# Moving group 0's last FFN tile (hidden transpose and output product) ahead of group 1's FFN, with the work-bank order and PE warm-up matmuls rearranged

A Trainium2 kernel in raw Bass, reviewed for correctness before it was run.

## The reference

~~~python
import numpy as np
import jax
import jax.numpy as jnp
def _softmax(x, axis=-1):
    return jax.nn.softmax(x, axis=axis)
def _gelu(x):
    return jax.nn.gelu(x, approximate=True)
def _silu(x):
    return jax.nn.silu(x)
def _sigmoid(x):
    return jax.nn.sigmoid(x)
def _layernorm(x, axis=-1, eps=1e-05):
    m = jnp.mean(x, axis=axis, keepdims=True)
    v = jnp.var(x, axis=axis, keepdims=True)
    return (x - m) / jnp.sqrt(v + eps)
def _scatter_add(tgt, idx, src, axis=0):
    return tgt.at[idx].add(src)
def _segment_sum(src, seg, n):
    return jax.ops.segment_sum(src, seg, n)
kernel_name = 'mk_xattn_ffn_d1_seqx_r8_34cb50'
def setup_inputs(seed: int=0):
    np.random.seed(seed)
    _w = jnp.asarray
    def _rec_inputs():
        import jax
        import jax.numpy as jnp
        _rk = jax.random.key(seed)
        x = 4.136e-05 + 0.9999 * jax.random.normal(jax.random.fold_in(_rk, 1), (4, 256, 256), jnp.float32)
        _lenS = 256 - jax.random.randint(jax.random.fold_in(_rk, 7), (4,), 0, max(1, 256 // 4) + 1, jnp.int32)
        _lenS2 = 256 - jax.random.randint(jax.random.fold_in(_rk, 8), (4,), 0, max(1, 256 // 4) + 1, jnp.int32)
        _ctx_1024P = jax.random.normal(jax.random.fold_in(_rk, 11), (4, 16, 128), jnp.float32)
        _ctx_1024c = jax.random.dirichlet(jax.random.fold_in(_rk, 511), 0.3 * jnp.ones((16,), jnp.float32), (4, 256))
        _ctx_1024t = jnp.einsum('bsk,bkd->bsd', _ctx_1024c, _ctx_1024P)
        _ctx_1024t = _ctx_1024t * jax.lax.rsqrt(jnp.mean(jnp.square(_ctx_1024t)) + 1e-12) * 0.953939
        ctx_1024 = -0.000292821 + 1.00034 * (_ctx_1024t + 0.3 * jax.random.normal(jax.random.fold_in(_rk, 611), (4, 256, 128), jnp.float32))
        return (x, ctx_1024)
    x, ctx_1024 = _rec_inputs()
    def _L0_xattn_setup():
        import jax, jax.numpy as jnp
        import numpy as np
        import math
        B, L, DM = (2, 256, 128)
        DS, DC, EXP = (16, 4, 2)
        DI = EXP * DM
        DR = math.ceil(DM / 16)
        DT_MIN, DT_MAX, DT_FLOOR = (0.001, 0.1, 0.0001)
        def _ssm_forward(hidden_states, z, in_proj_w, conv_w, conv_b, x_proj_w, dt_proj_w, dt_proj_b, A_log, D):
            b = hidden_states.shape[0]
            x = jnp.einsum('ed,bld->bel', in_proj_w, hidden_states)
            xp = jnp.pad(x, ((0, 0), (0, 0), (DC - 1, 0)))
            xc = jax.lax.conv_general_dilated(xp, conv_w[:, None, :], window_strides=(1,), padding='VALID', dimension_numbers=('NCH', 'OIH', 'NCH'), feature_group_count=DI)
            u = jax.nn.silu(xc + conv_b[None, :, None])
            x_dbl = jnp.einsum('ke,bel->bkl', x_proj_w, u)
            dt_lo = x_dbl[:, :DR]
            Bm = x_dbl[:, DR:DR + DS]
            Cm = x_dbl[:, DR + DS:]
            delta = jax.nn.softplus(jnp.einsum('er,brl->bel', dt_proj_w, dt_lo) + dt_proj_b[None, :, None])
            A = -jnp.exp(A_log)
            def step(state, xs):
                d_t, B_t, C_t, u_t = xs
                dA = jnp.exp(d_t[..., None] * A)
                state = state * dA + (d_t * u_t)[..., None] * B_t[:, None, :]
                y_t = jnp.einsum('ben,bn->be', state, C_t)
                return (state, y_t)
            xs = (jnp.moveaxis(delta, -1, 0), jnp.moveaxis(Bm, -1, 0), jnp.moveaxis(Cm, -1, 0), jnp.moveaxis(u, -1, 0))
            state0 = jnp.zeros((b, DI, DS), delta.dtype)
            _, ys = jax.lax.scan(step, state0, xs)
            y = jnp.moveaxis(ys, 0, -1)
            y = y + D[None, :, None] * u
            y = y * jax.nn.silu(z)
            return jnp.swapaxes(y, 1, 2)
        key = jax.random.key(seed)
        ks = jax.random.split(key, 8)
        hidden_states = jax.random.normal(ks[0], (B, L, DM), jnp.float32)
        z = jax.random.normal(ks[1], (B, DI, L), jnp.float32)
        in_proj_w = jax.random.normal(ks[2], (DI, DM), jnp.float32) * DM ** (-0.5)
        conv_w = jax.random.normal(ks[3], (DI, DC), jnp.float32) * DC ** (-0.5)
        conv_b = jnp.zeros((DI,), jnp.float32)
        x_proj_w = jax.random.normal(ks[4], (DR + 2 * DS, DI), jnp.float32) * DI ** (-0.5)
        dt_std = DR ** (-0.5)
        dt_proj_w = jax.random.uniform(ks[5], (DI, DR), jnp.float32, -dt_std, dt_std)
        dt = jnp.exp(jax.random.uniform(ks[6], (DI,), jnp.float32) * (math.log(DT_MAX) - math.log(DT_MIN)) + math.log(DT_MIN))
        dt = jnp.clip(dt, DT_FLOOR)
        dt_proj_b = dt + jnp.log(-jnp.expm1(-dt))
        A_log = jnp.log(jnp.broadcast_to(jnp.arange(1, DS + 1, dtype=jnp.float32), (DI, DS)))
        D = jnp.ones((DI,), jnp.float32)
        return dict(hidden_states=hidden_states, z=z, in_proj_w=in_proj_w, conv_w=conv_w, conv_b=conv_b, x_proj_w=x_proj_w, dt_proj_w=dt_proj_w, dt_proj_b=dt_proj_b, A_log=A_log, D=D)
    _L0_xattn_all = _L0_xattn_setup()
    _L0_xattn_in = {k: v for k, v in _L0_xattn_all.items() if k in ('in_proj_w', 'conv_w', 'conv_b', 'x_proj_w', 'dt_proj_w', 'dt_proj_b', 'A_log', 'D')}
    del _L0_xattn_all
    def _L0_ffn_setup():
        import jax, jax.numpy as jnp
        import numpy as np
        D_MODEL = 256
        HIDDEN = 4 * D_MODEL
        B, S = (2, 512)
        def bit_linear(x, w, b):
            gamma_x = jnp.clip(jnp.max(jnp.abs(x), axis=-1, keepdims=True), 1e-05, None)
            scale_x = 127.0 / gamma_x
            x_dq = jnp.clip(jnp.round(x * scale_x), -128.0, 127.0) / scale_x
            x_ste = x + jax.lax.stop_gradient(x_dq - x)
            gamma_w = jnp.clip(jnp.mean(jnp.abs(w)), 1e-05, None)
            w_dq = jnp.clip(jnp.round(w / gamma_w), -1.0, 1.0) * gamma_w
            w_ste = w + jax.lax.stop_gradient(w_dq - w)
            return jnp.einsum('bsd,hd->bsh', x_ste, w_ste) + b
        key = jax.random.key(seed)
        ks = jax.random.split(key, 7)
        std = 0.02
        return {'x': jax.random.normal(ks[0], (B, S, D_MODEL), dtype=jnp.float32), 'gate_w': jax.random.normal(ks[1], (HIDDEN, D_MODEL), dtype=jnp.float32) * std, 'gate_b': jnp.zeros((HIDDEN,), dtype=jnp.float32), 'val_w': jax.random.normal(ks[2], (HIDDEN, D_MODEL), dtype=jnp.float32) * std, 'val_b': jnp.zeros((HIDDEN,), dtype=jnp.float32), 'out_w': jax.random.normal(ks[3], (D_MODEL, HIDDEN), dtype=jnp.float32) * std, 'out_b': jnp.zeros((D_MODEL,), dtype=jnp.float32)}
    _L0_ffn_all = _L0_ffn_setup()
    _L0_ffn_in = {k: v for k, v in _L0_ffn_all.items() if k in ('gate_w', 'gate_b', 'val_w', 'val_b', 'out_w', 'out_b')}
    del _L0_ffn_all
    return {'x': x, 'ctx_1024': ctx_1024, 'L0_xattn_in_proj_w': _L0_xattn_in['in_proj_w'], 'L0_xattn_conv_w': _L0_xattn_in['conv_w'], 'L0_xattn_conv_b': _L0_xattn_in['conv_b'], 'L0_xattn_x_proj_w': _L0_xattn_in['x_proj_w'], 'L0_xattn_dt_proj_w': _L0_xattn_in['dt_proj_w'], 'L0_xattn_dt_proj_b': _L0_xattn_in['dt_proj_b'], 'L0_xattn_A_log': _L0_xattn_in['A_log'], 'L0_xattn_D': _L0_xattn_in['D'], 'L0_ffn_gate_w': _L0_ffn_in['gate_w'], 'L0_ffn_gate_b': _L0_ffn_in['gate_b'], 'L0_ffn_val_w': _L0_ffn_in['val_w'], 'L0_ffn_val_b': _L0_ffn_in['val_b'], 'L0_ffn_out_w': _L0_ffn_in['out_w'], 'L0_ffn_out_b': _L0_ffn_in['out_b']}
def reference(x, ctx_1024, L0_xattn_in_proj_w, L0_xattn_conv_w, L0_xattn_conv_b, L0_xattn_x_proj_w, L0_xattn_dt_proj_w, L0_xattn_dt_proj_b, L0_xattn_A_log, L0_xattn_D, L0_ffn_gate_w, L0_ffn_gate_b, L0_ffn_val_w, L0_ffn_val_b, L0_ffn_out_w, L0_ffn_out_b):
    import jax
    import jax.numpy as jnp
    def _L0_xattn_ref(hidden_states, z, in_proj_w, conv_w, conv_b, x_proj_w, dt_proj_w, dt_proj_b, A_log, D):
        import jax, jax.numpy as jnp
        import numpy as np
        import math
        B, L, DM = (2, 256, 128)
        DS, DC, EXP = (16, 4, 2)
        DI = EXP * DM
        DR = math.ceil(DM / 16)
        DT_MIN, DT_MAX, DT_FLOOR = (0.001, 0.1, 0.0001)
        def _ssm_forward(hidden_states, z, in_proj_w, conv_w, conv_b, x_proj_w, dt_proj_w, dt_proj_b, A_log, D):
            b = hidden_states.shape[0]
            x = jnp.einsum('ed,bld->bel', in_proj_w, hidden_states)
            xp = jnp.pad(x, ((0, 0), (0, 0), (DC - 1, 0)))
            xc = jax.lax.conv_general_dilated(xp, conv_w[:, None, :], window_strides=(1,), padding='VALID', dimension_numbers=('NCH', 'OIH', 'NCH'), feature_group_count=DI)
            u = jax.nn.silu(xc + conv_b[None, :, None])
            x_dbl = jnp.einsum('ke,bel->bkl', x_proj_w, u)
            dt_lo = x_dbl[:, :DR]
            Bm = x_dbl[:, DR:DR + DS]
            Cm = x_dbl[:, DR + DS:]
            delta = jax.nn.softplus(jnp.einsum('er,brl->bel', dt_proj_w, dt_lo) + dt_proj_b[None, :, None])
            A = -jnp.exp(A_log)
            def step(state, xs):
                d_t, B_t, C_t, u_t = xs
                dA = jnp.exp(d_t[..., None] * A)
                state = state * dA + (d_t * u_t)[..., None] * B_t[:, None, :]
                y_t = jnp.einsum('ben,bn->be', state, C_t)
                return (state, y_t)
            xs = (jnp.moveaxis(delta, -1, 0), jnp.moveaxis(Bm, -1, 0), jnp.moveaxis(Cm, -1, 0), jnp.moveaxis(u, -1, 0))
            state0 = jnp.zeros((b, DI, DS), delta.dtype)
            _, ys = jax.lax.scan(step, state0, xs)
            y = jnp.moveaxis(ys, 0, -1)
            y = y + D[None, :, None] * u
            y = y * jax.nn.silu(z)
            return jnp.swapaxes(y, 1, 2)
        return _ssm_forward(hidden_states, z, in_proj_w, conv_w, conv_b, x_proj_w, dt_proj_w, dt_proj_b, A_log, D)
    def _L0_ffn_ref(x, gate_w, gate_b, val_w, val_b, out_w, out_b):
        import jax, jax.numpy as jnp
        import numpy as np
        D_MODEL = 256
        HIDDEN = 4 * D_MODEL
        B, S = (2, 512)
        def bit_linear(x, w, b):
            gamma_x = jnp.clip(jnp.max(jnp.abs(x), axis=-1, keepdims=True), 1e-05, None)
            scale_x = 127.0 / gamma_x
            x_dq = jnp.clip(jnp.round(x * scale_x), -128.0, 127.0) / scale_x
            x_ste = x + jax.lax.stop_gradient(x_dq - x)
            gamma_w = jnp.clip(jnp.mean(jnp.abs(w)), 1e-05, None)
            w_dq = jnp.clip(jnp.round(w / gamma_w), -1.0, 1.0) * gamma_w
            w_ste = w + jax.lax.stop_gradient(w_dq - w)
            return jnp.einsum('bsd,hd->bsh', x_ste, w_ste) + b
        gate = jax.nn.silu(bit_linear(x, gate_w, gate_b))
        val = bit_linear(x, val_w, val_b)
        return bit_linear(gate * val, out_w, out_b)
    x = x + _L0_xattn_ref(ctx_1024, _layernorm(x, axis=-1), L0_xattn_in_proj_w, L0_xattn_conv_w, L0_xattn_conv_b, L0_xattn_x_proj_w, L0_xattn_dt_proj_w, L0_xattn_dt_proj_b, L0_xattn_A_log, L0_xattn_D)
    x = x + _L0_ffn_ref(_layernorm(x, axis=-1), L0_ffn_gate_w, L0_ffn_gate_b, L0_ffn_val_w, L0_ffn_val_b, L0_ffn_out_w, L0_ffn_out_b)
    return x
_drawn_inputs = setup_inputs
def setup_inputs(seed=0):
    import zlib
    import numpy as np
    out = dict(_drawn_inputs(seed))
    spreads = {'L0_xattn_conv_b': (0.0, 0.1),
     'L0_xattn_D': (1.0, 0.2),
     'L0_ffn_gate_b': (0.0, 0.8),
     'L0_ffn_val_b': (0.0, 0.8),
     'L0_ffn_out_b': (0.0, 0.1)}
    factors = {'L0_xattn_dt_proj_w': 6.254,
     'L0_ffn_gate_w': 4.974,
     'L0_ffn_val_w': 4.63,
     'L0_ffn_out_w': 4.227}
    for name, (base, spread) in spreads.items():
        noise = np.random.default_rng([zlib.crc32(name.encode()), seed]).standard_normal(out[name].shape)
        drawn = base * np.exp(spread * noise) if base else spread * noise
        out[name] = jnp.asarray(drawn.astype(out[name].dtype))
    for name, factor in factors.items():
        out[name] = (out[name] * factor).astype(out[name].dtype)
    return out
~~~

## The kernel before

This version passed the check below.

Parts that the change does not touch are left out, as marked.

~~~python
from contextlib import ExitStack
import concourse.bass as bass
from concourse import mybir
F32 = mybir.dt.float32
BF16 = mybir.dt.bfloat16
ALU = mybir.AluOpType
ACT = mybir.ActivationFunctionType
AX = mybir.AxisListType
P = 128
B, L, DM, DI = 4, 256, 128, 256
G, BG = 2, 2
EH, LB = DI // P, L // P
NS, DR, TAPS = 16, 8, 4
GT = BG * LB
W = BG * L
HID = 4 * DI
HT = HID // P
BANK = 512
CH = HID // BANK
MAGIC = 12582912.0
EPS = 1e-5
FLOOR = 1e-5
QMAX = 127.0
NDR = 4
ND = 3
NPS = 2
NB = 2
NBB = 3
NST = 3
NWS = 4
UNITS = NS * EH
CROW = P
PARTS = 3
VROW = 32
BROWS = VROW + PARTS * PARTS
PE_Z, ACT_Z, PE_ZLATE = (22, 23), (24, 25, 54, 55), 51
PE_PROJ, ACT_U, ACT_PROJ, ACT_SPLIT = 10, 9, 14, (18, 20)
PE_PRE, ACT_PRE = (15, 16), (17, 19)
POOL_SOFTPLUS = (11, 12, 13, 14)
DVE_SPLIT, DVE_DELTA = (13, 17), 27
ACT_WSUM, PE_WSUM, DVE_WSUM = (0, 2, 6), 12, 15
ACT_ROUND = (21, 23, 27)
PE_ROWS = (26, 27, 28, 29, 30, 31)
ACT_ROWS = (28, 30, 31, 32, 33, 35)
DVE_CLIP = (32, 34, 39)
DVE_GATED, DVE_STATS, DVE_INPUT = 33, 35, 37
POOL_SKIP, POOL_X1, POOL_RSTD, POOL_X1B = 9, 18, 19, 21
ACT_RND, POOL_PARTS = 40, 20
PE_COLS, ACT_COLS = 38, 41
PE_GATE, ACT_GATE = (39, 44, 51, 53), (44, 47, 56, 58)
PE_VAL, DVE_VAL, DVE_VAL2 = (45, 48, 59, 60), (46, 48, 60, 62), (47, 49, 61, 62)
ACT_QUANT, PE_TURN, ACT_TURN = (52, 54, 65, 68), (49, 54, 65), (53, 61, 67)
PE_OUT, DVE_OUT = (50, 58, 67), (51, 60)
POOL_C = (2, 5, 8, 13, 17, 19, 21, 24, 26, 28)
POOL_WAIT, SUM_WAIT = 3, 6
TURNS, WARM = (6, 6), (20, 3)
def on_pool(i):
    return i // EH in POOL_C
def rank(i):
    return sum(on_pool(k) == on_pool(i) for k in range(i))
def sums_at(j):
    return [i for i in range(max(0, j - SUM_WAIT), j)
            if 0 <= i < G * UNITS and j - (i - i % EH if on_pool(i) else i) == (SUM_WAIT if on_pool(i) else 2)]
SUMS = [i for j in range(G * UNITS + SUM_WAIT + 1) for i in sums_at(j)]
def work_tiles():
    first = ["inp", "ctx0", "conv0", "xin", "xproj", "dtw", "xc00", "conv1", "proj0", "pre00", "pre01", "ctx1"]
    scans = ["xc10", "xc11", "proj1", "wsum", "pre10", "pre11", "z0", "z1"]
    scans += [f"w{m}{k}" for m in "gvo" for k in range(4)]
    def tile(g, t, *kinds):
        names = {"gate": [f"gate{g}{t}{c}" for c in range(CH)], "val": [f"val{g}{t}{c}" for c in range(CH)],
                 "turn": [f"gt{g}{t}{k}" for k in range(CH)], "out": [f"out{g}{t}"]}
        return sum((names[kind] for kind in kinds), [])
    scans += ["q00", "q01", "acol00"] + tile(0, 0, "gate") + tile(0, 1, "gate")
    scans += tile(0, 0, "val") + tile(0, 1, "val") + tile(0, 0, "turn", "out") + ["z2", "z3"]
    scans += tile(0, 2, "gate") + tile(0, 3, "gate") + tile(0, 1, "turn", "out")
    scans += tile(0, 2, "val") + tile(0, 3, "val") + tile(0, 2, "turn", "out")
    last = ["q10"]
    for t in range(GT):
        last += tile(1, t, "gate")
        if t == 0:
            last += ["acol10"]
        if t > 1:
            last += tile(1, t - 2, "turn")
        last += tile(1, t, "val")
        if t > 1:
            last += tile(1, t - 2, "out")
        if t == 0:
            last += tile(0, GT - 1, "turn")
        if t == 1:
            last += ["q11", "acol11"] + tile(0, GT - 1, "out")
    for t in range(GT - 2, GT):
        last += tile(1, t, "turn", "out")
    tiles, used = {}, [0] * 8
    for names, banks in ((first, (0, 1, 2, 3)), (scans, (0, 1)), (last, (4, 5, 6, 7, 0, 1))):
        for i, name in enumerate(names):
            bank = banks[i % len(banks)]
            tiles[name] = (bank, used[bank])
            used[bank] += 1
    return tiles
def block_program(nc, x, ctx, in_proj_w, conv_w, conv_b, x_proj_w, dt_proj_w, dt_proj_b, A_log, D,
                  gate_w, gate_b, val_w, val_b, out_w, out_b, out):
    TILE = work_tiles()
    stack = ExitStack()
    with stack:
        def sb(name, shape, dt=F32):
            return stack.enter_context(nc.sbuf_tensor(name, shape, dt))
        def pb(name, shape, dt=F32):
            return stack.enter_context(nc.psum_tensor(name, shape, dt))
        def sem(name):
            return stack.enter_context(nc.semaphore(name))
        ident = sb("ident", [P, P])
        ones = sb("ones", [P, P])
        pick = sb("pick", [CROW, NS], BF16)
        sel = sb("sel", [CROW, NS, P], BF16)
        ctx_in = sb("ctx_in", [P, B * LB, DM])
        x_in = sb("x_in", [P, B * LB, DI])
        inproj = sb("inproj", [P, EH, DM])
        convw = sb("convw", [P, EH, TAPS])
        convb = sb("convb", [P, EH])
        xproj = sb("xproj", [DR + 2 * NS, DI])
        dtw = sb("dtw", [P, EH, DR])
        dtb = sb("dtb", [P, EH])
        alog = sb("alog", [P, EH, NS])
        dskip = sb("dskip", [P, EH])
        wstage = sb("wstage", [P, 3, HT * DI])
        gw = wstage[:, 0].rearrange("p (t d) -> p t d", t=HT)
        vw = wstage[:, 1].rearrange("p (t d) -> p t d", t=HT)
        ow = wstage[:, 2].rearrange("p (t h) -> p t h", t=EH)
        bias_in = sb("bias_in", [P, 2, HID // P])
        obias = sb("obias", [P, DI])
        wtap = sb("wtap", [P, TAPS, EH, DM])
        wtapT = sb("wtapT", [P, TAPS, EH, P])
        inpT = sb("inpT", [P, P])
        ctxT = sb("ctxT", [P, G, BG, L + TAPS - 1])
        xpM = sb("xpM", [P, EH, CROW])
        dtwT = sb("dtwT", [DR, EH, P])
        u = sb("u", [P, G, EH, W])
        proj = sb("proj", [CROW, W])
        cparts = sb("cparts", [CROW, G, W], BF16)
        b_wide = sb("b_wide", [P, NBB, NB, W])
        pre = sb("pre", [P, 2, W])
        mag = sb("mag", [P, 2, W])
        lnw = sb("lnw", [P, 2, W])
        delta = sb("delta", [P, G, EH, W])
        du = sb("du", [P, G, EH, W])
        aneg = sb("aneg", [P, EH, NS])
        skip = sb("skip", [P, G, EH, W])
        drive = sb("drive", [P, NDR, EH, W])
        state = sb("state", [P, NST, W])
        wstate = sb("wstate", [P, NWS, W])
        pool_state = sb("pool_state", [P, NPS, EH, W])
        pool_wstate = sb("pool_wstate", [P, EH, W])
        c_wide = sb("c_wide", [P, 2, W])
        stats = sb("stats", [P, B * LB, 6])
        mv = sb("mv", [P, B * LB, 2])
        nv = sb("nv", [P, 2, B * LB])
        shift = sb("shift", [P, B * LB])
        xhat = sb("xhat", [P, B * LB, DI])
        szT = sb("szT", [P, G, GT, DI])
        wabs = sb("wabs", [P, 4])
        wgam = sb("wgam", [P, 4])
        wrec = sb("wrec", [P, 4])
        ternary = sb("ternary", [P, 3, HT * DI], BF16)
        gwT = ternary[:, 0].rearrange("p (d n) -> p d n", d=2)
        vwT = ternary[:, 1].rearrange("p (d n) -> p d n", d=2)
        owT = ternary[:, 2].rearrange("p (h d) -> p h d", h=HT)
        junk = ternary[:].rearrange("p m n -> p (m n)").bitcast(F32)[:, 0:HT * DI]
        bias_parts = sb("bias_parts", [P, PARTS, 2, HID // P], BF16)
        bias_rows = sb("bias_rows", [BROWS, HID], BF16)
        x1 = xhat[:, 0:GT]
        hn = xhat[:, GT:2 * GT]
        x1b = [ctx_in[:].rearrange("p c d -> p (c d)").rearrange("p (t d) -> p t d", t=GT), x_in[:, 0:GT]]
# ... lines 173 to 190 left out
        bc_rows = nc.dram_tensor("bc_rows", (G * 2 * NS, W), F32, kind="Internal").ap()
        bias_split = nc.dram_tensor("bias_split", (2, PARTS, HID), BF16, kind="Internal").ap()
# ... lines 193 to 478 left out
        def _(act):
# ... lines 480 to 582 left out
            def ffn_scales(g, k):
                c = acol_columns(g, k)
                t = wait_full(act, f"acol{g}{k}")
                release(nc.scalar.activation(acol[:, c], t[0:BROWS, c], ACT.Copy), f"acol{g}{k}")
            def ffn_gate(g, t, func):
                act.wait_ge(s_deq, 1 + (g and 1 + t // LB))
                for c in range(CH):
                    name = f"gate{g}{t}{c}"
                    bank = wait_full(act, name)
                    release(nc.scalar.activation(gv[:, t, c * BANK:(c + 1) * BANK], bank[:], func,
                                                 scale=gam[:, 2, t:t + 1]), name)
            def late_silu(g, t):
                for c in range(CH):
                    wait_read(act, f"gate{g}{t}{c}")
                nc.scalar.activation(gv[:, t], gv[:, t], ACT.Silu).then_inc(s_silu, 1)
            def ffn_quantise(g, t):
                act.wait_ge(s_hscale, GT * g + t + 1)
                for c in range(CH):
                    v = gv[:, t, c * BANK:(c + 1) * BANK]
                    nc.scalar.activation(v, v, ACT.Copy, bias=MAGIC, scale=gam[:, 6, t:t + 1]).then_inc(s_gq, 1)
            def ffn_hidden(g, t):
                for k in range(CH):
                    name = f"gt{g}{t}{k}"
                    bank = wait_full(act, name)
                    release(nc.scalar.activation(gT[:, t % 2, 4 * k:4 * k + 4].rearrange("p h t -> p (h t)"), bank[:],
                                                 ACT.Copy, bias=-MAGIC), name)
            act.wait_ge(s_small, 16 * 4)
            wait_read(act, "xin")
            nc.scalar.activation(u[:, 0, 1], u[:, 0, 1], ACT.Silu, bias=convb[:, 1:2]).then_inc(s_u01, 1)
            t = wait_full(act, "xc00")
            release(nc.scalar.activation(u[:, 0, 0], t[:], ACT.Silu, bias=convb[:, 0:1]), "xc00")
            nc.scalar.preload_act_table_set("natural_log_exp_and_others")
            taps(1)
            projections(0)
            softplus_parts(0, 0)
            softplus_parts(0, 1)
            link(nc.scalar.activation(aneg[:], alog[:], ACT.Exp))
            link(nc.scalar.activation(aneg[:], aneg[:], ACT.Copy, scale=-1.0))
            for i in range(ACT_QUANT[-1] + 1):
                if i < G * UNITS:
                    decays(i)
                if i in ACT_WSUM:
                    weight_sum(ACT_WSUM.index(i))
                if i == ACT_U:
                    channels(1)
                    silu_of_z(0)
                    nc.scalar.preload_act_table_set("natural_log_exp_and_others")
                if i == ACT_PROJ:
                    projections(1)
                if i in ACT_SPLIT:
                    split_c(ACT_SPLIT.index(i))
                if i in ACT_PRE:
                    softplus_parts(1, ACT_PRE.index(i))
                if i in ACT_ROUND:
                    weight_round(ACT_ROUND.index(i))
                if i in ACT_ROWS:
                    for k in range(2):
                        weight_rows(*divmod(2 * ACT_ROWS.index(i) + k, 4))
                if i in ACT_Z:
                    gates(ACT_Z.index(i))
                if i == ACT_RND:
                    for t in range(GT):
                        ffn_round(0, t)
                if i == ACT_COLS:
                    ffn_half(0, 0)
                    ffn_half(0, 1)
                    ffn_scales(0, 0)
                if i in ACT_TURN:
                    ffn_hidden(0, ACT_TURN.index(i))
                if i in ACT_QUANT:
                    ffn_quantise(0, ACT_QUANT.index(i))
                if i in ACT_GATE:
                    t = ACT_GATE.index(i)
                    if t % 2 == 0:
                        ffn_gate(0, t, ACT.Copy)
                    else:
                        late_silu(0, t - 1)
                        ffn_gate(0, t, ACT.Silu)
                        if t == 1:
                            silu_of_z(1)
                        nc.scalar.preload_act_table_set("natural_log_exp_and_others")
            nc.scalar.preload_act_table_set("silu_and_others")
            for t in range(LB):
                ffn_round(1, t)
            ffn_half(1, 0)
            ffn_scales(1, 0)
            for t in range(LB, GT):
                ffn_round(1, t)
            for t in range(GT):
                ffn_gate(1, t, ACT.Silu)
                if t == 0:
                    ffn_hidden(0, GT - 1)
                if t == 1:
                    ffn_half(1, 1)
                    ffn_scales(1, 1)
                if t > 1:
                    ffn_hidden(1, t - 2)
                if t > 0:
                    ffn_quantise(1, t - 1)
            ffn_hidden(1, GT - 2)
            ffn_quantise(1, GT - 1)
            ffn_hidden(1, GT - 1)
        @block.vector
        def _(dve):
            done = [0]
            def link(ins):
                done[0] += 1
                ins.then_inc(s_dve, 1)
                dve.wait_ge(s_dve, done[0])
            def variance(src, t0, t1):
                for t in range(t0, t1):
                    last = nc.vector.bn_stats(stats[:, t], src[:, t])
                link(last)
                for t in range(t0, t1):
                    last = nc.vector.bn_aggr(mv[:, t], stats[:, t])
                last.then_inc(s_var, 1)
            def normalise(dst, src, t0, t1, done):
                for t in range(t0, t1):
                    nc.vector.tensor_scalar(dst[:, t], src[:, t], mv[:, t, 0:1], nv[:, 1, t:t + 1],
                                            ALU.subtract, ALU.mult).then_inc(done, 1)
            for t in decay:
                last = nc.vector.memset(t[:].rearrange("p (b l) -> p b l", b=BG)[:, :, 0:1], 0.0)
            last.then_inc(s_forget, 1)
            dve.wait_ge(s_first, 32)
            def scale_taps(eh):
                for k in range(TAPS):
                    nc.vector.tensor_scalar(wtap[:, k, eh], inproj[:, eh], convw[:, eh, k:k + 1], None,
                                            ALU.mult).then_inc(s_wtap, 1)
            scale_taps(0)
            def context(g):
                t = wait_full(dve, f"ctx{g}")
                release(nc.vector.tensor_copy(ctxT[:, g, :, TAPS - 1:],
                                              t[:].rearrange("p (b l) -> p b l", b=BG)), f"ctx{g}")
            context(0)
            scale_taps(1)
            t = wait_full(dve, "xin").rearrange("p (b l) -> p b l", b=BG)
            v = u[:, 0, 1].rearrange("p (b l) -> p b l", b=BG)
            nc.vector.tensor_scalar(v, t, convw[:, 1, TAPS - 1:TAPS], None, ALU.mult).then_inc(s_conv, 1)
            for s in range(1, TAPS):
                dve.wait_ge(s_conv, s)
                last = nc.vector.scalar_tensor_tensor(v[:, :, s:], t[:, :, :L - s],
                                                      convw[:, 1, TAPS - 1 - s:TAPS - s], v[:, :, s:],
                                                      ALU.mult, ALU.add)
                if s < TAPS - 1:
                    last.then_inc(s_conv, 1)
            release(last, "xin")
            def split_c_high(g):
                wait_read(dve, f"proj{g}")
                dve.wait_ge(s_const, 1)
                link(nc.vector.tensor_copy(cparts[:, g], proj[:]))
                link(nc.vector.tensor_tensor(proj[64:CROW], proj[64:CROW], cparts[64:CROW, g], ALU.subtract))
                link(nc.vector.tensor_copy(cparts[64:CROW, g], proj[64:CROW]))
            def split_c_low(g):
                link(nc.vector.tensor_tensor(proj[96:CROW], proj[96:CROW], cparts[96:CROW, g], ALU.subtract))
                nc.vector.tensor_copy(cparts[96:CROW, g], proj[96:CROW]).then_inc(s_cparts, 1)
            def rest_of_c(step):
                dve.wait_ge(s_chi, step + 1)
                if step == 0:
                    t = wait_full(dve, "proj1")
                    release(nc.vector.tensor_tensor(proj[64:CROW], t[64:CROW], cparts[64:CROW, 1], ALU.subtract),
                            "proj1")
                else:
                    nc.vector.tensor_tensor(proj[96:CROW], proj[96:CROW], cparts[96:CROW, 1],
                                            ALU.subtract).then_inc(s_crest, 1)
            def deltas(g, eh):
                t = du[:, g, eh]
                dve.wait_ge(s_expln, 2 * (EH * g + eh) + 1)
                link(nc.vector.tensor_scalar(t, mag[:, eh], 1.0, -1.0, ALU.add, ALU.add))
                link(nc.vector.tensor_tensor(t, t, mag[:, eh], ALU.subtract))
                wait_read(dve, f"pre{g}{eh}")
                link(nc.vector.tensor_tensor(t, pre[:, eh], t, ALU.subtract))
                dve.wait_ge(s_expln, 2 * (EH * g + eh) + 2)
                link(nc.vector.tensor_tensor(delta[:, g, eh], t, lnw[:, eh], ALU.add))
                nc.vector.tensor_tensor(t, delta[:, g, eh], u[:, g, eh], ALU.mult).then_inc(s_du, 1)
# ... lines 757 to 805 left out
            def scales(row, src, t0, t1, done=None):
                link(nc.vector.tensor_scalar(gam[:, src, t0:t1], gam[:, src, t0:t1], FLOOR, None, ALU.max))
                link(nc.vector.reciprocal(gam[:, row, t0:t1], gam[:, src, t0:t1]))
                last = nc.vector.tensor_scalar(gam[:, row, t0:t1], gam[:, row, t0:t1], QMAX, None, ALU.mult)
                if done is None:
                    link(last)
                else:
                    last.then_inc(done, 1)
            def ffn_input(g, t0, t1, step):
                if g:
                    wait_read(dve, "q01")
                dve.wait_ge(s_rstd, step + 1)
                normalise(hn, x1, t0, t1, s_hn)
                dve.wait_ge(s_hn, GT * g + t1)
                link(nc.vector.tensor_reduce(gam[:, 0, t0:t1], hn[:, t0:t1], axis=AX.X, op=ALU.max,
                                             apply_absolute_value=True))
                scales(1, 0, t0, t1, s_tok)
            def ffn_value(g, t, c):
                name = f"val{g}{t}{c}"
                bank = wait_full(dve, name)
                wait_read(dve, f"gate{g}{t}{c}")
                dve.wait_ge(s_deq, 1 + (g and 1 + t // LB))
                if g == 0 and t % 2 == 0:
                    dve.wait_ge(s_silu, t // 2 + 1)
                v = gv[:, t, c * BANK:(c + 1) * BANK]
                release(nc.vector.scalar_tensor_tensor(v, bank[:], gam[:, 3, t:t + 1], v, ALU.mult, ALU.mult), name)
            def ffn_scale(g, t):
                wait_read(dve, f"val{g}{t}{CH - 1}")
                link(nc.vector.tensor_reduce(gam[:, 5, t:t + 1], gv[:, t], axis=AX.X, op=ALU.max,
                                             apply_absolute_value=True))
                scales(6, 5, t, t + 1)
                nc.vector.tensor_scalar(gam[:, 7, t:t + 1], gam[:, 5, t:t + 1], wgam[:, 2:3], 1.0 / QMAX,
                                        ALU.mult, ALU.mult).then_inc(s_hscale, 1)
            def ffn_output(g, t):
                name = f"out{g}{t}"
                bank = wait_full(dve, name)
                dve.wait_ge(s_x1b, g + 1)
                release(nc.vector.scalar_tensor_tensor(fin[g][:, t], bank[:, 0:DI], gam[:, 7, t:t + 1], x1b[g][:, t],
                                                       ALU.mult, ALU.add), name)
            for g in range(G):
                dve.wait_ge(s_x[g], 16)
            variance(x_in, 0, B * LB)
            split_c_high(0)
            deltas(0, 0)
            deltas(0, 1)
            for i in range(G * UNITS):
                scan(i)
                if i and not on_pool(i - 1):
                    weigh(i - 1)
                if i == 0:
                    split_c_low(0)
                    context(1)
                if i == DVE_WSUM:
                    weight_scales()
                if i in DVE_SPLIT:
                    rest_of_c(DVE_SPLIT.index(i))
                if i == DVE_DELTA:
                    deltas_rest()
                if i in DVE_CLIP:
                    clip_weights(DVE_CLIP.index(i))
                if i == DVE_GATED:
                    gate_and_add(0)
                if i == DVE_STATS:
                    dve.wait_ge(s_x1, 1)
                    variance(x1, 0, GT)
                if i == DVE_INPUT:
                    ffn_input(0, 0, GT, 1)
                if i in DVE_OUT:
                    ffn_output(0, DVE_OUT.index(i))
                if i in DVE_VAL:
                    ffn_value(0, DVE_VAL.index(i), 0)
                if i in DVE_VAL2:
                    ffn_value(0, DVE_VAL2.index(i), 1)
                    ffn_scale(0, DVE_VAL2.index(i))
            weigh(2 * UNITS - 1)
            gate_and_add(1)
            for h in range(BG):
                dve.wait_ge(s_half[h], 1)
                variance(x1, h * LB, (h + 1) * LB)
            for h in range(BG):
                ffn_input(1, h * LB, (h + 1) * LB, 2 + h)
            ffn_output(0, GT - 2)
            for t in range(GT):
                for c in range(CH):
                    ffn_value(1, t, c)
                ffn_scale(1, t)
                if t == 1:
                    ffn_output(0, GT - 1)
                if t > 1:
                    ffn_output(1, t - 2)
            for t in range(GT - 2, GT):
                ffn_output(1, t)
        @block.tensor
        def _(pe):
            filled = [0] * 8
            def work_tile(name):
                bank, k = TILE[name]
                assert k == filled[bank], f"{name} out of order"
                filled[bank] += 1
                if k:
                    pe.wait_ge(read[bank], k)
                return banks[bank]
            def fill(ins, name):
                ins.then_inc(full[TILE[name][0]], 1)
            def turn(dst, src, **flags):
                return nc.tensor.matmul(dst, lhsT=src, rhs=ident[0:src.shape[0], 0:src.shape[0]], start=True,
                                        stop=True, is_transpose=True, **flags)
            def context(g):
                name = f"ctx{g}"
                t = work_tile(name)
                pe.wait_ge(s_ctx[g], 16)
                for k in range(GT):
                    last = turn(t[:, k * P:(k + 1) * P], ctx_in[:, g * GT + k])
                fill(last, name)
            def taps(eh):
                name = f"conv{eh}"
                t = work_tile(name)
                for k in range(TAPS):
                    pe.wait_ge(s_wtap, TAPS * eh + k + 1)
                    last = turn(t[:, k * P:(k + 1) * P], wtap[:, k, eh])
                fill(last, name)
            def idle_turns(k):
                for _ in range(k):
                    turn(cwide[:, 0:P], ident[:])
            pe.wait_ge(s_ident, 1)
            idle_turns(TURNS[0])
            pe.wait_ge(s_first, 32)
            t = work_tile("inp")
            fill(turn(t[:, 0:P], inproj[:, 1]), "inp")
            idle_turns(TURNS[1])
            context(0)
            taps(0)
            t = work_tile("xin")
            wait_read(pe, "inp")
            wait_read(pe, "ctx0")
            fill(nc.tensor.matmul(t[:], lhsT=inpT[:], rhs=ctxT[:, 0, :, TAPS - 1:], start=True, stop=True), "xin")
            pe.wait_ge(s_projw, 32)
            t = work_tile("xproj")
            for eh in range(EH):
                last = turn(t[:, eh * 64:eh * 64 + DR + 2 * NS], xproj[:, eh * P:(eh + 1) * P])
            fill(last, "xproj")
            t = work_tile("dtw")
            for eh in range(EH):
                last = turn(t[0:DR, eh * P:(eh + 1) * P], dtw[:, eh])
            fill(last, "dtw")
            def convolve_tap(g, eh, k):
                name = f"xc{g}{eh}"
                t = banks[TILE[name][0]]
                if k == 0:
                    work_tile(name)
                last = nc.tensor.matmul(t[:], lhsT=wtapT[:, k, eh], rhs=ctxT[:, g, :, k:k + L],
                                        start=k == 0, stop=k == TAPS - 1)
                if k == TAPS - 1:
                    fill(last, name)
            def project(g):
                name = f"proj{g}"
                t = work_tile(name)
                if g == 0:
                    wait_read(pe, "xproj")
                for eh in (1, 0):
                    wait_u(pe, g, eh)
                    last = nc.tensor.matmul(t[0:CROW, :], lhsT=xpM[:, eh], rhs=u[:, g, eh], start=eh == 1,
                                            stop=eh == 0)
                fill(last, name)
            def pre_delta(g, eh):
                name = f"pre{g}{eh}"
                t = work_tile(name)
                wait_read(pe, f"proj{g}")
                if g == 0:
                    wait_read(pe, "dtw")
                fill(nc.tensor.matmul(t[:], lhsT=dtwT[:, eh], rhs=proj[0:DR], start=True, stop=True), name)
            def gates(k):
# ... lines 978 to 981 left out
                for sb_ in range(LB):
                    for lb in range(LB):
                        o = lb * DI + sb_ * P
                        last = turn(t[:, o:o + P], src[:, k % BG * LB + sb_, lb * P:(lb + 1) * P])
                fill(last, name)
            def add_to_y(src, g, eh, start):
# ... lines 988 to 1022 left out
            def weight_rows(m, k):
# ... lines 1024 to 1026 left out
                for b in range(4):
                    if m < 2:
                        src = (gw, vw)[m][:, (k % 2) * 4 + b, (k // 2) * P:(k // 2 + 1) * P]
                    else:
                        src = ow[:, b % 2, (2 * k + b // 2) * P:(2 * k + b // 2 + 1) * P]
                    last = turn(t[:, b * P:(b + 1) * P], src)
                fill(last, name)
            def ffn_half(g, h):
# ... lines 1035 to 1037 left out
                for d in range(2):
                    for k in range(2):
                        o = (d * 2 + k) * P
                        last = turn(t[:, o:o + P], hn[:, 2 * h + k, d * P:(d + 1) * P])
                fill(last, name)
            def ffn_scales(g, h):
# ... lines 1044 to 1047 left out
                for k in range(c.start // P, c.stop // P):
                    last = turn(t[0:BROWS, k * P:(k + 1) * P], apart[:, k, 0:BROWS])
                fill(last, name)
            def ffn_operands(kind, c):
# ... lines 1052 to 1065 left out
            def ffn_product(g, t, c, kind):
# ... lines 1067 to 1070 left out
                    wait_read(pe, f"q{g}{h}")
                    wait_read(pe, f"acol{g}{h}")
                    if g == 0:
                        pe.wait_ge(s_wclip, 1)
                        pe.wait_ge(s_brows, 16 * 2 * PARTS)
                if (g, t, c, kind) == (0, 0, 0, "val"):
                    pe.wait_ge(s_wclip, 2)
                ffn_activations(g, t, c, kind)
                ffn_bias(g, t, c, kind)
            def ffn_hidden(g, t, k):
                name = f"gt{g}{t}{k}"
                bank = work_tile(name)
                pe.wait_ge(s_gq, CH * (GT * g + t) + k + 1)
                for h in range(4):
                    last = turn(bank[:, h * P:(h + 1) * P], gv[:, t, (4 * k + h) * P:(4 * k + h + 1) * P])
                fill(last, name)
            def ffn_output(g, t):
                name = f"out{g}{t}"
                bank = work_tile(name)
                wait_read(pe, f"gt{g}{t}{CH - 1}")
                if g == 0 and t == 0:
                    pe.wait_ge(s_wclip, 3)
                for h in range(HT):
                    last = nc.tensor.matmul(bank[:, 0:DI], lhsT=gT[:, t % 2, h], rhs=owT[:, h], start=h == 0,
                                            stop=h == HT - 1)
                fill(last, name)
            def ffn_products(g, t, kind):
                for c in range(CH):
                    ffn_product(g, t, c, kind)
            def ffn_turn(g, t):
                for k in range(CH):
                    ffn_hidden(g, t, k)
            def warm(k):
                for _ in range(k):
                    nc.tensor.matmul(cwide[:], lhsT=sel[:, 0], rhs=cparts[:, 1], start=True, stop=True)
            pe.wait_ge(s_const, 1)
            wait_read(pe, "conv0")
            for k in range(TAPS):
                convolve_tap(0, 0, k)
            taps(1)
            project(0)
            pre_delta(0, 0)
            pre_delta(0, 1)
            context(1)
            spread_c(0)
            for name in ("pre01", "ctx1"):
                wait_read(pe, name)
            skips(0)
            for i in range(PE_OUT[-1] + 1):
                scan_step(i)
                if i < EH * TAPS:
                    if i == 0:
                        wait_read(pe, "conv1")
                    convolve_tap(1, *divmod(i, TAPS))
                if i in PE_Z:
                    gates(PE_Z.index(i))
                if i == PE_PROJ:
                    project(1)
                if i == PE_WSUM:
                    weight_sum()
                if i in PE_PRE:
                    pre_delta(1, PE_PRE.index(i))
                if i in PE_ROWS:
                    for k in range(2):
                        weight_rows(*divmod(2 * PE_ROWS.index(i) + k, 4))
                if i == PE_COLS:
                    ffn_half(0, 0)
                    ffn_half(0, 1)
                    ffn_scales(0, 0)
                if i in PE_TURN:
                    ffn_turn(0, PE_TURN.index(i))
                if i in PE_OUT:
                    ffn_output(0, PE_OUT.index(i))
                if i == PE_ZLATE:
                    gates(BG)
                    gates(BG + 1)
                if i in PE_GATE:
                    ffn_products(0, PE_GATE.index(i), "gate")
                if i in PE_VAL:
                    ffn_products(0, PE_VAL.index(i), "val")
            wait_weighed(pe, G * UNITS - 1)
            warm(WARM[0])
            ffn_half(1, 0)
            warm(WARM[1])
            for t in range(GT):
                if t == 0:
                    wait_read(pe, "q10")
                    for c in range(CH):
                        ffn_activations(1, 0, c, "gate")
                    ffn_scales(1, 0)
                    for c in range(CH):
                        ffn_activations(1, 0, c, "val")
                    wait_read(pe, "acol10")
                    for kind in ("gate", "val"):
                        for c in range(CH):
                            ffn_bias(1, 0, c, kind)
                    ffn_turn(0, GT - 1)
                    continue
                ffn_products(1, t, "gate")
                if t > 1:
                    ffn_turn(1, t - 2)
                ffn_products(1, t, "val")
                if t == 1:
                    ffn_half(1, 1)
                    ffn_scales(1, 1)
                    ffn_output(0, GT - 1)
                else:
                    ffn_output(1, t - 2)
            for t in range(GT - 2, GT):
                ffn_turn(1, t)
                ffn_output(1, t)
_INS = ["x", "ctx_1024", "L0_xattn_in_proj_w", "L0_xattn_conv_w", "L0_xattn_conv_b", "L0_xattn_x_proj_w",
        "L0_xattn_dt_proj_w", "L0_xattn_dt_proj_b", "L0_xattn_A_log", "L0_xattn_D", "L0_ffn_gate_w",
        "L0_ffn_gate_b", "L0_ffn_val_w", "L0_ffn_val_b", "L0_ffn_out_w", "L0_ffn_out_b"]
def kernel(**inputs):
    import numpy as np
    import concourse.bacc as bacc
    from concourse.bass_utils import run_bass_kernel_spmd
    nc = bacc.Bacc("TRN2", target_bir_lowering=False, num_devices=1)
    arrays, args = {}, []
    for name in _INS:
        a = np.ascontiguousarray(inputs[name])
        arrays[f"in_{name}"] = a
        args.append(nc.dram_tensor(f"in_{name}", a.shape, mybir.dt.from_np(a.dtype), kind="ExternalInput").ap())
    args.append(nc.dram_tensor("out_0", (B, L, DI), F32, kind="ExternalOutput").ap())
    block_program(nc, *args)
    r = run_bass_kernel_spmd(nc, [arrays], core_ids=[0])
    return r.results[0]["out_0"]
~~~

## The change

Between the end of the scan and group 1's quantised activations, the tensor engine had only dummy matmuls to run. The change fills that gap with real work: the hidden transposes and output product of group 0's tile 3 now run right after `wait_weighed(pe, G * UNITS - 1)`. Short warm-up bursts between the steps keep the array clock up. The work-tile list and the ScalarE and VectorE programs are reordered to match, which takes this tile out of group 1's FFN stream.

~~~diff
--- before.py
+++ after.py
@@ -52,9 +52,9 @@
 ACT_QUANT, PE_TURN, ACT_TURN = (52, 54, 65, 68), (49, 54, 65), (53, 61, 67)
 PE_OUT, DVE_OUT = (50, 58, 67), (51, 60)
 POOL_C = (2, 5, 8, 13, 17, 19, 21, 24, 26, 28)
 POOL_WAIT, SUM_WAIT = 3, 6
-TURNS, WARM = (6, 6), (20, 3)
+TURNS, WARM = (6, 6), (3, 4, 4, 2)
 def on_pool(i):
     return i // EH in POOL_C
 def rank(i):
     return sum(on_pool(k) == on_pool(i) for k in range(i))
@@ -73,9 +73,9 @@
     scans += ["q00", "q01", "acol00"] + tile(0, 0, "gate") + tile(0, 1, "gate")
     scans += tile(0, 0, "val") + tile(0, 1, "val") + tile(0, 0, "turn", "out") + ["z2", "z3"]
     scans += tile(0, 2, "gate") + tile(0, 3, "gate") + tile(0, 1, "turn", "out")
     scans += tile(0, 2, "val") + tile(0, 3, "val") + tile(0, 2, "turn", "out")
-    last = ["q10"]
+    last = tile(0, GT - 1, "turn", "out") + ["q10"]
     for t in range(GT):
         last += tile(1, t, "gate")
         if t == 0:
             last += ["acol10"]
@@ -83,12 +83,10 @@
             last += tile(1, t - 2, "turn")
         last += tile(1, t, "val")
         if t > 1:
             last += tile(1, t - 2, "out")
-        if t == 0:
-            last += tile(0, GT - 1, "turn")
         if t == 1:
-            last += ["q11", "acol11"] + tile(0, GT - 1, "out")
+            last += ["q11", "acol11"]
     for t in range(GT - 2, GT):
         last += tile(1, t, "turn", "out")
     tiles, used = {}, [0] * 8
     for names, banks in ((first, (0, 1, 2, 3)), (scans, (0, 1)), (last, (4, 5, 6, 7, 0, 1))):
@@ -661,18 +659,17 @@
                         if t == 1:
                             silu_of_z(1)
                         nc.scalar.preload_act_table_set("natural_log_exp_and_others")
             nc.scalar.preload_act_table_set("silu_and_others")
+            ffn_hidden(0, GT - 1)
             for t in range(LB):
                 ffn_round(1, t)
             ffn_half(1, 0)
             ffn_scales(1, 0)
             for t in range(LB, GT):
                 ffn_round(1, t)
             for t in range(GT):
                 ffn_gate(1, t, ACT.Silu)
-                if t == 0:
-                    ffn_hidden(0, GT - 1)
                 if t == 1:
                     ffn_half(1, 1)
                     ffn_scales(1, 1)
                 if t > 1:
@@ -884,14 +881,13 @@
                 variance(x1, h * LB, (h + 1) * LB)
             for h in range(BG):
                 ffn_input(1, h * LB, (h + 1) * LB, 2 + h)
             ffn_output(0, GT - 2)
+            ffn_output(0, GT - 1)
             for t in range(GT):
                 for c in range(CH):
                     ffn_value(1, t, c)
                 ffn_scale(1, t)
-                if t == 1:
-                    ffn_output(0, GT - 1)
                 if t > 1:
                     ffn_output(1, t - 2)
             for t in range(GT - 2, GT):
                 ffn_output(1, t)
@@ -1149,10 +1145,14 @@
                 if i in PE_VAL:
                     ffn_products(0, PE_VAL.index(i), "val")
             wait_weighed(pe, G * UNITS - 1)
             warm(WARM[0])
+            ffn_turn(0, GT - 1)
+            warm(WARM[1])
+            ffn_output(0, GT - 1)
+            warm(WARM[2])
             ffn_half(1, 0)
-            warm(WARM[1])
+            warm(WARM[3])
             for t in range(GT):
                 if t == 0:
                     wait_read(pe, "q10")
                     for c in range(CH):
@@ -1163,18 +1163,16 @@
                     wait_read(pe, "acol10")
                     for kind in ("gate", "val"):
                         for c in range(CH):
                             ffn_bias(1, 0, c, kind)
-                    ffn_turn(0, GT - 1)
                     continue
                 ffn_products(1, t, "gate")
                 if t > 1:
                     ffn_turn(1, t - 2)
                 ffn_products(1, t, "val")
                 if t == 1:
                     ffn_half(1, 1)
                     ffn_scales(1, 1)
-                    ffn_output(0, GT - 1)
                 else:
                     ffn_output(1, t - 2)
             for t in range(GT - 2, GT):
                 ffn_turn(1, t)
~~~

## The check

The check is the build for the chip, then a run in the instruction-level simulator with its race detector on. The run must end, and the outputs must be finite and agree with the reference within bounds. The ways it can end:

A. it passes
B. a data race: two accesses to the same memory (SBUF, PSUM or DRAM) that nothing orders, a PSUM bank conflict among them
C. a semaphore race: a wait that different increments can meet, or an increment or clear that is not ordered with a wait and can change what the wait sees
D. deadlock or hang: instructions wait on each other for ever, whether the build finds the cycle, the simulator stops, or the run times out
E. NaN or inf turns up in an output or on the way
F. wrong values: finite, but they differ from the reference by more than the check allows
G. a read of memory that was never written or still holds another tile's data, or an access out of bounds
H. the build refuses the kernel: no space, an operand or instruction that the hardware rules do not allow, or a check of the builder such as low-precision accumulation
I. the chip stops the program with an error

## The review, before the run

**Tile order.** `last` now begins gt030, gt031, out03, q10, gate100, gate101, acol10, val100, val101. Over banks (4,5,6,7,0,1) that gives gt030=4, gt031=5, out03=6, q10=7, gate100=0, gate101=1, acol10=4. The PE issues them in this order, through t=1 (gate11x, val11x, q11, acol11) and the later tiles. `assert k == filled[bank]` therefore holds, and the `full`/`read` counts follow from `TILE`.

**Deadlock.** `ffn_turn(0, 3)` waits for `s_gq` up to 8. ScalarE reaches 8 at i=68, inside its loop. Its `ffn_hidden(0, GT - 1)` now comes before any wait on group 1. `ffn_output(0, 3)` on the PE needs only gt031 to be read. VectorE takes out02 and then out03 after `ffn_input(1, …)`, and the PE needs neither to produce q10. No cycle found.

**SBUF reuse.**
- `gT[:, 1]`: out01's matmuls precede gt030 in PE order, and ScalarE waits for that fill. Safe.
- `gv[:, 3]`: read by the transposes before gate130 is filled. Safe.
- `gam[:, 7, 3]`: read by VectorE in `ffn_output(0, 3)` and rewritten by its later `ffn_scale(1, 3)`, with `link` waits on `s_dve` between the two. Safe.
- `fin[0][:, 3]`: written directly after tile 2, which was already stored at this point. Its alias is not shown, so a small doubt remains.

**PSUM banks held by the scan.** The early tiles use banks 0–3 and the scan tiles use 0 and 1. Before `skips(0)` the PE waits for pre01 (bank 2) and ctx1 (bank 3). So the y accumulator, 4×256 fp32 per partition or two banks, sits in 2 and 3. That leaves 4–7 for the buffers live from the start: most likely the three `decay` buffers (`ND = 3`) and `cwide`. `spread_c(0)` and the idle transposes use `cwide` before those waits, which fits. The definitions are in omitted lines, so this is inference.

Reusing the decay banks after the last weigh is sound, because `scan(63)` precedes `weigh(63)` on VectorE.

**Warm-up target: the place that deserves the least trust.** `warm` is shown whole: `nc.tensor.matmul(cwide[:], lhsT=sel[:, 0], rhs=cparts[:, 1], start=True, stop=True)`. It calls no `work_tile`, waits on no `read`, and overwrites a full 512-column bank.

In the old order q10 was in bank 4 and was the only live `last` tile when `warm(WARM[1])` ran. `cwide` in 5, 6 or 7 was harmless there. In the new order each of the four banks holds an unread tile when some burst runs:
- `cwide`=4 or 5: gt030 or gt031 is filled, then `warm(WARM[1])` runs (4 matmuls).
- `cwide`=6: out03 is filled, then `warm(WARM[2])` runs (4).
- `cwide`=7: q10 is filled, then `warm(WARM[3])` runs (2).

The natural layout, decay in 4–6 and `cwide` in 7, gives the q10 case. The PE signals `full[7]` at the last q10 transpose and then streams two matmuls into bank 7. ScalarE's `ffn_half(1, 0)` waits only for that fill and reads the same bank. Nothing orders the read before the warm writes, so it could quantise broadcast C rows in place of normalised activations. The Trainium skill's PSUM page says a TensorE write and a ScalarE read of one bank and quadrant at once is a collision, and that the hardware does not arbitrate.

If y for group 1 were in 4–7 instead, the early gt030, gt031 or out03 write would meet `gate_and_add(1)` still reading. The old q10 wait for group 1's input covered that; `wait_weighed` does not. The change is safe only if `cwide` is in bank 2 or 3 and y reaches no lower than bank 7 in this range. The explicit pre01 and ctx1 waits argue against that.

**Numerics.** The arithmetic is unchanged. Wrong values would come only from the overwrite, and the race detector should report the unordered access first.

Chances: A 9%, B 82%, C 1%, D 2%, E 1%, F 3%, G 1%, H 1%, I 0%.

Forecast: B

## The result

The version failed with a data race.

~~~text
PsumBankConflict: PSUM bank conflict (core 0): Activation READ(cwide) and the earlier PE WRITE(cwide) both use PSUM bank 5, partitions 0-31, and nothing orders them: the earlier instruction is PE instruction #554 and engine Activation is only synchronized with PE instructions through #552. Two engines may not access one 2048-byte PSUM bank within the same 32-partition quadrant at the same time, reads included and whether or not their bytes overlap (here partitions 0-127 on PE and 0-127 on Activation): the bank is one single-ported RAM per partition and the hardware does not arbitrate. On trn2 the NEFF runs to completion and NRT reports TRAINIUM_NC_ERROR_TYPE_PSUM_COLLISION (NRT_EXEC_COMPLETED_WITH_ERR, code 1004), a colliding read can return corrupted data and a colliding Activation or DVE write is mostly dropped; measured for every pairing of a PE write, an Activation read or write and a DVE read or write in one block, clean across quadrants and across banks. Order the two with a semaphore wait, or put them on different banks. (neuron-cc's scheduler fences such pairs, in a pass concourse does not run; Tile serializes the accesses to each PSUM bank.)
Prior Instruction I-2382 :  PE Matmult out=[dt.float32@cwide_set:[[512, 128], [1, 512]]] in=[dt.bfloat16@cparts_set+512:[[1024, 128], [1, 512]], dt.bfloat16@sel_set:[[2048, 128], [1, 128]]] start_tensor_calc=True stop_tensor_calc=True tile_size=(128, 128) tile_position=(0, 0) 
Current Instruction I-773 : ACT Activation wait:S[bank_full7]>=1 out=[dt.bfloat16@qT_set:[[1024, 128], [512, 2], [1, 256]]] in=[dt.float32@cwide_set:[[512, 128], [1, 512]], -12582912, 1, 0] func=ActivationFunctionType.Copy  update:S[bank_read7]++1
~~~

## The repair

A later version passed the same check. Against the failing version:

~~~diff
--- before.py
+++ after.py
@@ -47,19 +47,19 @@
 POOL_SKIP, POOL_X1, POOL_RSTD, POOL_X1B = 9, 18, 19, 21
 ACT_RND, POOL_PARTS = 40, 20
 PE_COLS, ACT_COLS = 38, 41
 PE_GATE, ACT_GATE = (39, 44, 51, 53), (44, 47, 56, 58)
 PE_VAL, DVE_VAL, DVE_VAL2 = (45, 48, 59, 60), (46, 48, 60, 62), (47, 49, 61, 62)
 ACT_QUANT, PE_TURN, ACT_TURN = (52, 54, 65, 68), (49, 54, 65), (53, 61, 67)
 PE_OUT, DVE_OUT = (50, 58, 67), (51, 60)
 POOL_C = (2, 5, 8, 13, 17, 19, 21, 24, 26, 28)
 POOL_WAIT, SUM_WAIT = 3, 6
-TURNS, WARM = (6, 6), (3, 4, 4, 2)
+TURNS, WARM = (6, 6), (3, 4, 4, 0)
 def on_pool(i):
     return i // EH in POOL_C
 def rank(i):
     return sum(on_pool(k) == on_pool(i) for k in range(i))
 def sums_at(j):
     return [i for i in range(max(0, j - SUM_WAIT), j)
             if 0 <= i < G * UNITS and j - (i - i % EH if on_pool(i) else i) == (SUM_WAIT if on_pool(i) else 2)]
 SUMS = [i for j in range(G * UNITS + SUM_WAIT + 1) for i in sums_at(j)]
 def work_tiles():
~~~

## Why

The work bank with index 7 is the PSUM tensor `cwide`. The message shows this directly: the ScalarE instruction that waits on `bank_full7` reads `cwide`. The tool's "PSUM bank 5" is the physical bank, and 7 is the index in the kernel's own `banks` list.

`warm` writes that tensor. Its line is `nc.tensor.matmul(cwide[:], lhsT=sel[:, 0], rhs=cparts[:, 1], start=True, stop=True)`. It covers all 512 columns of all 128 partitions and takes no part in the tile protocol. It calls no `work_tile`, waits on no `read` count and signals nothing.

**Before the change.** `last` began with q10, and its banks start (4, 5, 6, 7, 0, 1). q10 was therefore in bank 4 and bank 7 belonged to acol10, whose transposes came later. The burst after `ffn_half(1, 0)` wrote a bank that held no live tile of this phase.

**After the change.** `last = tile(0, GT - 1, "turn", "out") + ["q10"]` puts three tiles in front: gt030 in 4, gt031 in 5, out03 in 6, q10 in 7. The PE program then runs `ffn_half(1, 0)` followed by `warm(WARM[3])`, and `WARM` is `(3, 4, 4, 2)`.

1. The last of q10's four transposes carries the `fill`, so `bank_full7` becomes 1.
2. The PE streams two warm matmuls into the same bank without waiting.
3. ScalarE's `ffn_half(1, 0)` wakes on `S[bank_full7]>=1` and reads the bank into `qT`.
4. The PE waits for that read at `wait_read(pe, "q10")`, which stands after the burst.

The numbers agree. ScalarE is synchronised with the PE through #552 and the conflicting write is #554. That fits the filling transpose at #552 and the two warm matmuls at #553 and #554. The prior instruction's operands, `cparts_set+512` and `sel_set`, are those of `warm`. The read's output `qT_set` and its bias of -12582912 fit q10's copy.

More is wrong than simultaneous access. With `start=True` the warm matmul overwrites the bank. A read that came wholly after it would take rows of group 1's C where q10's rounded activations should be.

**The repair.** It changes one number: `WARM` becomes `(3, 4, 4, 0)`. `warm(0)` runs its loop no times, so nothing writes `cwide` between q10's fill and its read. The next tile in bank 7 is gate110, the tenth name in `last`, and `work_tile` makes it wait for `read[7]` to reach 1. This removes the unordered write, so it cures the fault and does not merely hide it.

The bursts of 3, 4 and 4 stay in the passing version. They are harmless because they write bank 7 after `wait_weighed(pe, G * UNITS - 1)` and before q10's transposes on the same in-order engine. gt030, gt031 and out03, which are live during some of them, lie in other banks. The moved tile, the new `last` order and the reordered ScalarE and VectorE calls also stay, so none of them is a fault by itself. The new tile order matters to this fault only in that it put q10 into the bank that `warm` uses.

Putting those two matmuls before `ffn_half(1, 0)`, as `(3, 4, 6, 0)`, should be equally sound (not run). The evidence does not settle how many values of q10 the simulator would have corrupted, or what the lost burst costs in time.

## On a chip

Yes, by the documented rules, though no chip run is shown. The Trainium skill's PSUM page says that a TensorE write and a ScalarE read of one bank and quadrant at once raise a collision error and that the colliding read mostly gets wrong data; the tool message also reports the collision error and says that a colliding read can return corrupted data. Even without overlap, the code's `start=True` matmul replaces q10's contents, so a read that comes later would feed wrong activations to group 1's FFN.

## The review in hindsight

The forecast B was right, and the review named the mechanism. The deciding step was to place each name of `last` on its bank and compare that with a writer outside the protocol: "It calls no `work_tile`, waits on no `read`, and overwrites a full 512-column bank."

The index of `cwide` was in lines left out. The review inferred it from the waits for pre01 and ctx1 before `skips(0)`, and called "decay in 4–6 and `cwide` in 7" the natural layout. The message confirmed index 7, and the two matmuls after q10's fill match the reported instruction numbers.

One description is loose. The review says ScalarE "could quantise broadcast C rows". The message shows a Copy with bias -12582912, so this step only removes the rounding constant. C rows read there would come out near minus 12.6 million, a far grosser error than the phrase suggests. The forecast did not depend on it.

## What to carry to other kernels

When tiles are dealt to banks in list order, adding names at the front can move the tiles behind them to other banks. Work out the bank of each tile again and compare it with every writer that bypasses the tile protocol, dummy warm-up matmuls included. A warm-up matmul is a real PSUM write: one that covers a whole bank must be ordered after every earlier reader of that bank and before the next tile's first write there. A filler that was harmless in the old order has to be checked afresh in the new one.
